# A change to a kernel

A Trainium2 kernel in raw Bass. Each change is traced through the code before it is run; then its result is given, and at the end why.

## The inputs

From the reference program:

~~~python
kernel_name = 'mk_adaln_d1_jaxref_r8_39fba8'
_drawn_inputs = setup_inputs
def setup_inputs(seed: int=0):
    np.random.seed(seed)
    _w = jnp.asarray
    def _L0_attn_setup():
        import jax, jax.numpy as jnp
        import numpy as np
        N_HEADS = 16
        def _alibi_causal_mask(T, n_heads, dtype):
            slopes = (1.0 / jnp.power(2.0, jnp.arange(1, n_heads + 1, dtype=dtype)))[:, None, None]
            idx = jnp.arange(T)
            rel = (idx[None, :] - idx[:, None]).astype(dtype)
            alibi = jnp.tril(rel)
            causal = jnp.where(idx[None, :] > idx[:, None], -jnp.inf, 0.0).astype(dtype)
            return (alibi + causal)[None, :, :] * slopes
        key = jax.random.key(seed)
        ks = jax.random.split(key, 5)
        B, T, C = (2, 256, 128)
        scale = 0.02
        return {'x': jax.random.normal(ks[0], (B, T, C), dtype=jnp.float32), 'W_attn': jax.random.normal(ks[1], (C, 3 * C), dtype=jnp.float32) * scale, 'b_attn': jax.random.normal(ks[2], (3 * C,), dtype=jnp.float32) * scale, 'W_proj': jax.random.normal(ks[3], (C, C), dtype=jnp.float32) * scale, 'b_proj': jax.random.normal(ks[4], (C,), dtype=jnp.float32) * scale}
    _L0_attn_in = _L0_attn_setup()
    def _L0_ffn_setup():
        import jax, jax.numpy as jnp
        import numpy as np
        B, S, D, F_DIM, E, TOPK = (2, 128, 128, 512, 8, 2)
        key = jax.random.key(seed)
        k0, k1, k2, k3 = jax.random.split(key, 4)
        hidden_states = jax.random.normal(k0, (B, S, D), dtype=jnp.float32)
        router_w = jax.random.normal(k1, (E, D), dtype=jnp.float32) * 0.02
        w1 = jax.random.normal(k2, (E, F_DIM, D), dtype=jnp.float32) * 0.02
        w2 = jax.random.normal(k3, (E, D, F_DIM), dtype=jnp.float32) * 0.02
        expert_scale = jnp.ones((E,), dtype=jnp.float32)
        return {'hidden_states': hidden_states, 'router_w': router_w, 'w1': w1, 'w2': w2, 'expert_scale': expert_scale}
    _L0_ffn_in = _L0_ffn_setup()
    _L0_c = _w((lambda *s: np.random.randn(*s).astype(np.float32) * 0.05)(1, 128))
    _L0_wmod = _w((lambda *s: np.random.randn(*s).astype(np.float32) * 0.05)(128, 6 * 128) * 128 ** (-0.5))
    _d = {'L0_attn_x': _L0_attn_in['x'], 'L0_attn_W_attn': _L0_attn_in['W_attn'], 'L0_attn_b_attn': _L0_attn_in['b_attn'], 'L0_attn_W_proj': _L0_attn_in['W_proj'], 'L0_attn_b_proj': _L0_attn_in['b_proj'], 'L0_ffn_router_w': _L0_ffn_in['router_w'], 'L0_ffn_w1': _L0_ffn_in['w1'], 'L0_ffn_w2': _L0_ffn_in['w2'], 'L0_ffn_expert_scale': _L0_ffn_in['expert_scale'], 'L0_c': _L0_c, 'L0_wmod': _L0_wmod}
    _x0 = _d['L0_attn_x']
    _d['L0_attn_x'] = jax.random.normal(jax.random.fold_in(jax.random.key(seed), 1), (1, 2048, 128), dtype=_x0.dtype)
    del _x0
    return _d
def setup_inputs(seed=0):
    import zlib
    import numpy as np
    out = dict(_drawn_inputs(seed))
    spreads = {'L0_ffn_expert_scale': (1.0, 0.6)}
    factors = {'L0_attn_W_attn': 8.0,
     'L0_attn_b_attn': 8.0,
     'L0_attn_W_proj': 8.0,
     'L0_attn_b_proj': 8.0,
     'L0_ffn_router_w': 7.208,
     'L0_ffn_w1': 6.346,
     'L0_ffn_w2': 6.311,
     'L0_c': 5.332,
     'L0_wmod': 5.65}
    for name, (base, spread) in spreads.items():
        noise = np.random.default_rng([zlib.crc32(name.encode()), seed]).standard_normal(out[name].shape)
        drawn = base * np.exp(spread * noise) if base else spread * noise
        out[name] = jnp.asarray(drawn.astype(out[name].dtype))
    for name, factor in factors.items():
        out[name] = (out[name] * factor).astype(out[name].dtype)
    return out
~~~

## The kernel

This version passes the check below. Parts that the changes do not touch are left out, as marked.

~~~python
from contextlib import ExitStack
import numpy as np
import concourse.bass as bass
from concourse import mybir
T, C, H, D = 2048, 128, 16, 8
P = 128
NT = T // P
CW = 512
NC_ = T // CW
TPC = CW // P
HG = 4
G = H // HG
E, F, TOPK = 8, 512, 2
# ... lines 14 to 63 stand in the diff
    return rows_
PLAN = {first: plan(first) for first in (True, False)}
def turns(p, first, last):
# ... lines 67 to 82 left out
PROJECT = {19: 0, 21: 1, 27: 2}
# ... lines 84 to 91 left out
def take(e, s, n):
    e.wait_ge(s, n)
    e.sem_inc(s, -n)
class Own:
# ... lines 96 to 101 left out
    def wait(self, n=None):
        self.e.wait_ge(self.s, self.n if n is None else n)
# ... lines 104 to 107 left out
def build(nc, a):
    fp32, bf16, fp32r = mybir.dt.float32, mybir.dt.bfloat16, mybir.dt.float32r
    ALU, ACT, AX = mybir.AluOpType, mybir.ActivationFunctionType, mybir.AxisListType
    ds = bass.ds
    with ExitStack() as ctx:
        def sb(name, shape, dt=fp32):
            return ctx.enter_context(nc.sbuf_tensor(name, shape, dt))
        def under(name, shape, dt=fp32):
            with nc.sbuf_tensor(name, shape, dt) as t:
                return t
        def sem(name):
# ... lines 119 to 125 stand in the diff
        wproj = sb("wproj_sb", [P, G, C])
        ccol = sb("ccol", [P, 1])
        probs = under("probs", [P, 2, HG, CW])
        hs_lo = sb("hs_lo", [P, 2, FC, CW], fp32r)
        early = probs[:, :, :, :].rearrange("p k h t -> p (k h t)")
# ... lines 131 to 149 left out
        h_hi = sb("h_hi", [P, T], fp32r)
        w1_hi = sb("w1_hi", [P, E * F], fp32r)
        q32 = sb("q32", [P, 2, CW])
        res = sb("res", [P, 2, CW])
# ... lines 154 to 173 stand in the diff
        yT = q32
        yB = res[:, :, :].rearrange("p k (b q) -> p k b q", q=32)
        late = pieces[:, :, :, :, :].rearrange("p a b c t -> p (a b c t)").bitcast(fp32)
# ... lines 177 to 185 left out
        rank = sb("rank", [P, NT, E])
        hot = sb("hot", [P, 2, NT, E])
# ... lines 188 to 209 stand in the diff
        silu_c, silbc_s, mod_ps, gate_s = sem("silu_c"), sem("silbc_s"), sem("mod_ps"), sem("gate_s")
        var_s, rstd_s, xn_s, xT_ps, hT_s = sem("var_s"), sem("rstd_s"), sem("xn_s"), sem("xT_ps"), sem("hT_s")
        qk_ps, v_ps, q32_s, v_s, piece_s = sem("qk_ps"), sem("v_ps"), sem("q32_s"), sem("v_s"), sem("piece_s")
        piece_out = [sem(f"piece_out{c}") for c in range(NC_)]
        aug0_in = [sem(f"aug0_in{c}") for c in range(NC_)]
        aug_in, aug_free, const_in = sem("aug_in"), sem("aug_free"), [sem("const_in0"), sem("const_in1")]
        s1_ready, s1_free = sem("s1_ready"), sem("s1_free")
        nmax_s, nmp_s = sem("nmax_s"), sem("nmp_s")
        s2_ready, exp_done = sem("s2_ready"), sem("exp_done")
# ... lines 219 to 224 stand in the diff
        w2_dve, lo_s, back_s, acc_s = sem("w2_dve"), sem("lo_s"), sem("back_s"), sem("acc_s")
        ct_ps, ct_s, ct_out, cb_used, comb_s = sem("ct_ps"), sem("ct_s"), sem("ct_out"), sem("cb_used"), sem("comb_s")
        cb_in = [sem(f"cb_in{e}") for e in range(E)]
        hhi_s = sem("hhi_s")
        w1_s, hlo_s = sem("w1_s"), sem("hlo_s")
        lg_ps, lg_s, pe_s, d_s, ed_s = sem("lg_ps"), sem("lg_s"), sem("pe_s"), sem("d_s"), sem("ed_s")
        up_ready, hs_ready, y_ready, y_free = (sem(n) for n in ("up_ready", "hs_ready", "y_ready", "y_free"))
# ... lines 232 to 309 stand in the diff
                sp.dma_start(comb_dram[n, :, :].rearrange("n e p -> (n e) p"), combT[:, :]).then_inc(ct_out, 16)
                sp.wait_ge(ct_out, 16 * (k + 1))
            def load_weights(c, first):
                for e in range(E):
                    if not first:
                        take(sp, cb_used, 1)
                    src = comb_dram[ds(c * TPC, TPC), e, :].unsqueeze(0).to_broadcast([P, TPC, P])
                    sp.dma_start(combB[e].rearrange("p (n t) -> p n t", n=TPC), src).then_inc(cb_in[e], 16)
            def store_output(c):
                take(sp, out_s, 1)
                sp.dma_start(o_v[:, ds(c * TPC, TPC), :], x_sb[:, ds(c * TPC, TPC), :]).then_inc(stored, 16)
# ... lines 321 to 331 left out
        def _(pe):
            mm = nc.tensor.matmul
# ... lines 334 to 349 left out
            for c in range(NC_):
# ... lines 351 to 363 left out
                if c == 0:
                    pe.wait_ge(silbc_s, 1)
                    pe.wait_ge(modc_s, 1)
                    for n, m in enumerate((2, 5)):
                        last = mm(b1[:, 3, n * C:(n + 1) * C], silbc[:, :], wmod[:, m * C:(m + 1) * C], start=True, stop=True)
# ... lines 369 to 374 stand in the diff
            def project(c, i):
                if i == 0:
                    pe.wait_ge(yn_s, NC_ * (G - 1) + c + 1)
                    pe.wait_ge(wp_s, 1)
                    if 0 < c < NC_ - 1:
                        pe.wait_ge(x2_s, c)
                t = (TPC * c + i) * P
                for g in range(G):
                    last = mm(banks(c)[0][:, i * C:(i + 1) * C], yn[:, g * T + t:g * T + t + P], wproj[:, g, :], start=(g == 0), stop=(g == G - 1))
                if i == TPC - 1:
                    last.then_inc(pj_ps, 1)
# ... lines 386 to 390 left out
            def logits(c):
# ... lines 392 to 395 left out
                for i in range(TPC):
                    t = (TPC * c + i) * P
                    last = mm(banks(c)[2][:, i * E:(i + 1) * E], hT[:, t:t + P], rwT[:, :], start=True, stop=True)
                last.then_inc(lg_ps, 1)
            def turn_weights(k):
                pe.wait_ge(comb_s, k + 1)
# ... lines 402 to 447 stand in the diff
                        pe.wait_ge(*freed[k])
                def value_products(p):
                    j, kbs = STEPS[p - 1]
                    pe.wait_ge(exp_done, HG * p)
                    if kbs[0] == 0:
                        take(pe, yT_pe, 1)
                    if kbs[0] == TPC * j:
                        take(pe, v_ready, 1)
                    at_ = 0
                    for kb in kbs:
                        w = width(j, kb)
                        for hh in range(HG):
                            ins = mm(pv[32 * hh:32 * hh + 32, CW - w:CW], v_cur[:, kb, hh, :], probs[:, (p - 1) % 2, hh, at_:at_ + w],
                                     start=(kb == 0), stop=(p == START[j + 1]), skip_group_check=True)
                            if hh == 0 and (p - 1 == 0 or (p - 1 - START[3] in (4, 8, 12))):
# ... lines 463 to 468 stand in the diff
                            pass1(TSTART[u + 1] + SETTLE)
# ... lines 470 to 498 stand in the diff
                        for way, do in ((TURN, turn_late), (LOGITS, logits)):
                            if p in way:
                                do(way[p])
                        if p == WEIGHTS_AT:
# ... lines 503 to 523 stand in the diff
            pe.wait_ge(lraw_s, NC_ - 1)
            pe.sem_inc(lo_s, RING1)
            pe.sem_inc(y_free, 2)
# ... lines 527 to 531 left out
            def chunk(t0, number):
                def down(e):
                    pe.wait_ge(lo_s, RING1 + FC * (e + 1))
# ... lines 535 to 571 left out
        def _(dve):
            own = Own(dve, dve_s)
# ... lines 574 to 584 left out
            def scale_tokens(c):
                dve.wait_ge(rstd_s, NC_ + c + 1)
# ... lines 587 to 593 left out
            dve.wait_ge(mod_ps, 1)
            own.inc(nc.vector.tensor_scalar(modc[:, 1:4:2], b1[:, 3, 1:4:2], 1.0, None, ALU.add))
# ... lines 596 to 602 stand in the diff
                dve.wait_ge(v_ps, c + 1)
                nc.vector.tensor_tensor(v_all[:, TPC * c:TPC * (c + 1), :], b1[:, 2, :].rearrange("p (b c) -> p b c", b=TPC),
                                        bv_bc[:, None, :].to_broadcast([P, TPC, C]), ALU.add).then_inc(v_s, 1)
            def gates():
# ... lines 607 to 610 left out
                own.wait()
                own.inc(nc.vector.tensor_tensor(gabs[:, :, :], g_ps, gabs[:, :, :], ALU.max))
                own.wait()
                own.inc(nc.vector.tensor_scalar(gabs[:, :, :], gabs[:, :, :], 0.25, None, ALU.max))
                own.wait()
                nc.vector.scalar_tensor_tensor(gate[:, :, :], gsgn[:, :, :], -1.0, gabs[:, :, :], ALU.add, ALU.mult).then_inc(gate_s, 1)
            for c in range(NC_):
# ... lines 618 to 626 stand in the diff
                    nc.vector.tensor_tensor(pieces[:, c % 2, n, 2, :], res[:, n, :], pieces[:, c % 2, n, 1, :], ALU.subtract).then_inc(piece_s, 1)
                if c < NC_ - 1:
                    biased_values(c)
# ... lines 630 to 636 stand in the diff
                mine.inc(nc.vector.transpose(yB[:, k, :, :].rearrange("p b q -> p (b q)"), yT[:, k, :]))
                mine.wait()
                nc.vector.reciprocal(rl[:, k, :], yB[:, k, :, D]).then_inc(rl_s, 1)
# ... lines 640 to 644 left out
            def group(first, last):
                n_task, at = 0, 0 if first else LEAD
                for p in range(-1, NSTEP):
# ... lines 648 to 654 left out
                    if last:
# ... lines 656 to 658 left out
                                do(way[p])
                        if p == WEIGHTS_AT:
# ... lines 661 to 677 stand in the diff
                            mine.wait()
                            nc.vector.tensor_reduce(nmax[:, j % 2, :, :].rearrange("p r h -> p (r h)"), part[:, j % 2, :, 0:j + 1], AX.X, ALU.max,
                                                    negate=True).then_inc(nmax_s, 1)
                dve.sem_inc(s1_ready, -n_task)
                mine.reset()
            V = nc.vector
            def step(ins):
                own.inc(ins)
                own.wait()
# ... lines 687 to 702 left out
            def route(k, part):
# ... lines 704 to 730 left out
                if part == 3:
# ... lines 732 to 735 left out
                    for b in range(TOPK):
                        step(V.tensor_tensor(hot[:, b, n, :], hot[:, b, n, :], wtop[:, b, n].unsqueeze(2).to_broadcast(wide), ALU.mult))
                    step(V.tensor_tensor(comb[:, n, :], hot[:, 0, n, :], hot[:, 1, n, :], ALU.add))
                    V.tensor_tensor(comb[:, n, :], comb[:, n, :], scale_bc[:, None, :].to_broadcast(wide), ALU.mult).then_inc(comb_s, 1)
            def keep_weights(k):
                dve.wait_ge(ct_ps, k + 1)
# ... lines 742 to 749 stand in the diff
                own.inc(V.tensor_copy(w2_hi[:, n, :], w2T[:, n, :]))
                own.wait()
                V.tensor_tensor(w2_lo[:, n, :], w2T[:, n, :], w2_hi[:, n, :].bitcast(fp32), ALU.subtract).then_inc(w2_dve, 1)
# ... lines 753 to 764 left out
            def chunk(t_last, number):
                def add(e):
# ... lines 767 to 811 left out
        def _(act):
# ... lines 813 to 816 left out
            own = Own(act, act_s)
# ... lines 818 to 859 left out
            def group(first, last):
                n2 = 0
                def turned(u, n2):
                    act.wait_ge(s2_ready, n2)
                    copy = nc.scalar.activation(rows[:, u % 2, :], b2[0:3 * HG, (n2 - 1) % RING2, 0:CW // 2].bitcast(bf16), ACT.Copy)
                    if first and u == 0:
                        own.inc(copy)
                        own.wait()
                        send_rows(act, 0, 0)
                    else:
                        copy.then_inc(rows_s, 1)
                for u in turns(-1, first, last):
                    n2 += 1
                    turned(u, n2)
                for p in range(NSTEP + 1):
                    if p < NSTEP:
                        w = PASS2[p] // HG
                        if p >= 2:
                            act.wait_ge(pv_done, p - 1)
                        for hh in range(HG):
                            n2 += 1
                            act.wait_ge(s2_ready, n2)
                            nc.scalar.activation(probs[:, p % 2, hh, 0:w], b2[:, (n2 - 1) % RING2, 0:w], ACT.Exp).then_inc(exp_done, 1)
                        for u in turns(p, first, last):
                            n2 += 1
                            turned(u, n2)
                    if last and p in TURN:
                        features(TURN[p], 1)
                    if last and p in ROUTE_EXP:
                        route_exp(0, ROUTE_EXP[p])
                    if p in START[1:]:
                        j = START.index(p) - 1
                        act.wait_ge(pv_done, p)
                        nc.scalar.activation(yT[:, j % 2, :], pv[:, :], ACT.Copy).then_inc(yT_dve, 1)
                        nc.scalar.activation(tick[:, 8 + j:9 + j], ident[:, 0:1], ACT.Copy).then_inc(yT_pe, 1)
# ... lines 895 to 902 stand in the diff
                    e, f = divmod(n, FC)
                    if number == 0 and f == 0 and LAST_WAY.get(e) == "turn":
# ... lines 905 to 911 left out
                act.sem_inc(up_ready, -E * FC)
            chunk(0)
            chunk(1)
            with act.Fori(2, NC_):
                chunk(None)
# ... lines 917 to 930 stand in the diff
                pool.wait_ge(var_s, norms[0])
                n = slice(TPC * c, TPC * (c + 1))
                own.inc(nc.gpsimd.tensor_scalar(rstd[:, n], mv[:, n, 1], EPS, None, ALU.add))
                own.wait()
                if setup:
                    own.inc(nc.gpsimd.tensor_tensor(rstd[:, n], rstd[:, n], neg_half[:, 0:TPC], ALU.pow))
                    own.wait()
                    own.inc(nc.gpsimd.tensor_tensor(nmr[:, n], rstd[:, n], mv[:, n, 0], ALU.mult))
                    own.wait()
                    nc.gpsimd.tensor_scalar(nmr[:, n], nmr[:, n], -1.0, None, ALU.mult).then_inc(rstd_s, 1)
                else:
                    nc.gpsimd.tensor_tensor(rstd[:, n], rstd[:, n], neg_half[:, 0:TPC], ALU.pow).then_inc(rstd_s, 1)
# ... lines 943 to 960 stand in the diff
                b = slice(TPC * q, TPC * (q + 1))
                src = v_all[:, b, ds(g * HG * D, HG * D)].rearrange("p b (h d) -> p b h d", d=D)
                nc.gpsimd.tensor_copy(v_cur[:, b, :, 0:D], src).then_inc(v_ready, 1)
# ... lines 964 to 985 left out
            def group(g, first, last):
                for p in range(-1, NSTEP + 1):
                    for u in turns(p, first, last):
                        cut_maxima(u)
                    if p == 1:
                        take(pool, v_used, 1)
                        values(3, g)
                    if last and p in PROJECT:
                        deviation(PROJECT[p])
                    for base, j in NORM_AT:
                        if not (first and j == 3):
                            if p == base + 1:
                                spread(j)
                            if p == base + 3:
                                normal(j, g - 1 if j == 3 else g)
                    for q in range(3):
                        if p == START[3] + TPC * (q + 1) + 1:
                            take(pool, v_used, 1)
                            if not last:
                                values(q, g + 1)
                    if last and p in HIGH:
                        c = HIGH[p]
                        pool.wait_ge(hT_s, NC_ + c + 1)
                        t = slice(CW * c, CW * (c + 1))
                        nc.gpsimd.tensor_copy(h_hi[:, t], hT[:, t]).then_inc(hhi_s, 1)
                    if last and p in W1_AT:
                        e = W1_AT.index(p)
                        if e == 0:
                            pool.wait_ge(late_in, 5 * 16)
                        w = slice(e * F, (e + 1) * F)
                        own.inc(nc.gpsimd.tensor_copy(w1_hi[:, w], w1T[:, w]))
                        own.wait()
# ... lines 1018 to 1025 stand in the diff
            for e in range(2, E):
                n = slice(e * FC, (e + 1) * FC)
                own.inc(nc.gpsimd.tensor_copy(w2_hi[:, n, :], w2T[:, n, :]))
                own.wait()
                nc.gpsimd.tensor_tensor(w2_lo[:, n, :], w2T[:, n, :], w2_hi[:, n, :].bitcast(fp32), ALU.subtract).then_inc(w2_pool, 1)
                if e == 3:
                    deviation(NC_ - 1)
def kernel(L0_attn_x, L0_attn_W_attn, L0_attn_b_attn, L0_attn_W_proj, L0_attn_b_proj, L0_ffn_router_w, L0_ffn_w1, L0_ffn_w2,
# ... lines 1034 to 1039 left out
    wproj = np.zeros((HG, 32, G, C), f32)
    wproj[:, 0:D] = np.asarray(L0_attn_W_proj).reshape(G, HG, D, C).transpose(1, 2, 0, 3)
    wproj[0, D, 0] = np.asarray(L0_attn_b_proj)
    slope = (2.0 ** -np.arange(1, H + 1)).astype(f32)[:, None]
    t = np.arange(T)
    one = np.ones((H, T), f32)
    alibi = np.stack([np.stack([-P * slope * (t // P), one, -slope * (t % P), one]),
                      np.stack([one, P * slope * (t // P), one, slope * (t % P)])]).astype(ml_dtypes.bfloat16)
    q, k = np.arange(P)[:, None], np.arange(P)[None, :]
    mask = np.zeros((P, CW), f32)
# ... lines 1050 to 1076 left out
~~~

## The check

Each version is built for the chip and then run in the instruction-level simulator with its race detector on. The run must end, and the outputs must be finite and agree with the reference within bounds. A version can fail by a data race, a semaphore race, a deadlock, NaN or inf, wrong values, a read of memory that it has not written, or a refusal by the build. The simulator fills memory that was never written with NaN and refuses most reads of bytes that still belong to an earlier tile.

## Change 1, to the kernel above

~~~diff
--- before.py
+++ after.py
@@ -14,50 +14,50 @@
 FC = F // P
 EPS = 1e-5
 BIG = -1e30
-PAIR = 3 * D
-ALIBI0 = 3 * PAIR
-MAX0 = 93
+PAIRS = HG // 2
+HALF = P // 2
+PRODUCTS = 6
+ALIBI0 = PRODUCTS * D
+MAX0 = ALIBI0 + 4
 ROWS1, ROWS2 = MAX0, MAX0 + 3
-PAD0 = 64
 STEPS = [(j, kbs) for j in range(NC_) for kbs in [[kb] for kb in range(TPC * j)] + [[TPC * j], [TPC * j + 1, TPC * j + 3], [TPC * j + 2]]]
 NSTEP = len(STEPS)
 START = [[s[0] for s in STEPS].index(j) for j in range(NC_)] + [NSTEP]
-TASKS = [(j, c, r, hh) for j in range(NC_) for c in range(j + 1) for r in range(TPC) for hh in range(HG)]
-TSTART = [TPC * HG * j * (j + 1) // 2 for j in range(NC_ + 1)]
+TASKS = [(j, c, r, b) for j in range(NC_) for c in range(j + 1) for r in range(TPC) for b in range(PAIRS)]
+TSTART = [TPC * PAIRS * j * (j + 1) // 2 for j in range(NC_ + 1)]
 NTASK = len(TASKS)
-LEAD = 88
-FIRST_LEAD = 14
-SETTLE = 7
-VALUES_AFTER = {True: 2, False: 3}
-SECTION = 4
+LEAD = 44
+FIRST_LEAD = 7
+SETTLE = 4
 RING1, RING2 = 4, 3
+SLOTS = 2
 def width(j, sb):
     return CW - P * max(0, sb - TPC * j)
-OVER = 60
+OVER = 80
 PASS2 = [HG * sum(width(j, kb) for kb in kbs) for j, kbs in STEPS]
 PASS2_END = [sum(PASS2[:p]) for p in range(NSTEP + 1)]
 def task_width(k):
     j, c, r, _ = TASKS[k % NTASK]
     return (r + 1) * P if c == j else CW
 def vector_work(k):
-    return sum(task_width(i) + OVER for i in range(k))
+    return sum(2 * task_width(i) + OVER for i in range(k))
 def plan(first):
     if first:
-        knots = [(PASS2_END[START[j]], vector_work(TSTART[j + 1] + SETTLE + (12 if j else FIRST_LEAD))) for j in range(NC_)]
+        knots = [(PASS2_END[START[j]], vector_work(TSTART[j + 1] + SETTLE + (6 if j else FIRST_LEAD))) for j in range(NC_)]
         knots.append((PASS2_END[NSTEP], vector_work(NTASK + LEAD)))
     else:
         knots = [(0, vector_work(LEAD)), (PASS2_END[NSTEP], vector_work(NTASK + LEAD))]
     k, rows_ = 0 if first else LEAD, []
     for p in range(NSTEP):
         row = []
-        for hh in range(HG):
-            x = PASS2_END[p] + hh * PASS2[p] // HG
+        for b in range(PAIRS):
+            x = PASS2_END[p] + b * PASS2[p] // PAIRS
             for (x0, y0), (x1, y1) in zip(knots, knots[1:]):
                 if x0 <= x <= x1:
                     want = y0 + (y1 - y0) * (x - x0) / (x1 - x0)
             while k < NTASK + LEAD and vector_work(k + 1) <= want:
                 k += 1
-            if p == NSTEP - 1 and hh == HG - 1:
+            if p == NSTEP - 1 and b == PAIRS - 1:
                 k = NTASK + LEAD
             row.append(k)
         rows_.append(row)
@@ -119,7 +119,8 @@
             return ctx.enter_context(nc.semaphore(name))
         x_sb = sb("x_sb", [P, NT, C])
         ident = sb("ident_sb", [P, P])
-        mask = sb("mask_sb", [P, CW])
+        acc = sb("acc", [P, CW])
+        tmp = sb("tmp", [P, CW])[:, :]
         wqkv = sb("wqkv", [P, 3 * C])
         bqk = sb("bqk", [P, 2])
         bv_bc = sb("bv_bc", [P, C])
@@ -154,20 +155,21 @@
         pieces = sb("pieces", [P, 2, 2, 3, CW], bf16)
         v_all = xn
         v_cur = sb("v_cur", [P, NT, HG, 32])
-        q_aug = under("q_aug", [P, 2 * HG * T], bf16)
         w1T = under("w1T_sb", [P, E * F])
         w1_lo = sb("w1_lo", [P, E * F], fp32r)
-        w2_hi = sb("w2_hi", [P, E * FC, C], fp32r)
-        k_aug = under("k_aug", [P, 2 * HG * T], bf16)
         w2T = under("w2T_sb", [P, E * FC, C])
         w2_lo = sb("w2_lo", [P, E * FC, C], fp32r)
+        q_aug = under("q_aug", [P, 2, PAIRS, T], bf16)
+        w2_hi = sb("w2_hi", [P, E * FC, C], fp32r)
+        k_aug = under("k_aug", [P, 2, PAIRS, T], bf16)
         hs_hi = sb("hs_hi", [P, 2, FC, CW], fp32r)
         part = sb("part", [P, 2, TPC * HG, NC_])
-        junk = sb("junk", [P, RING1, CW], bf16)
         nmax = sb("nmax", [P, 2, TPC, HG])
         nres = sb("nres", [P, 2, TPC, HG])
         nmp = sb("nmp", [P, 2, TPC, 3, HG], bf16)
         identb = sb("identb", [P, P], bf16)
+        mask32 = sb("mask_sb", [P, P])
+        maskQ = sb("maskQ", [P, P], bf16)
         maskT = sb("maskT_sb", [P, P], bf16)
         rows = sb("rows", [3 * HG, 2, CW], bf16)
         tick = sb("tick", [P, 32])
@@ -188,22 +190,18 @@
         wtop = sb("wtop", [P, 2, NT])
         comb = sb("comb", [P, NT, E])
         hs = probs
-        acc = mask
-        tmp = junk[:, :, :].rearrange("p a t -> p (a t)").bitcast(fp32)[:, 0:CW]
         combT = sb("combT", [2 * TPC * E, P])
         combB = [yn[:, (e // 2) * T + (e % 2) * CW:(e // 2) * T + (e % 2) * CW + CW] for e in range(E)]
         b1 = ctx.enter_context(nc.psum_tensor("b1", [P, RING1, CW], fp32))
         b2 = ctx.enter_context(nc.psum_tensor("b2", [P, RING2, CW], fp32))
         pv = ctx.enter_context(nc.psum_tensor("pv", [P, CW], fp32))
-        q_dram = nc.dram_tensor("q_scratch", (3, P, 3, T), bf16, kind="Internal").ap()
+        q_dram = nc.dram_tensor("q_scratch", (P, PRODUCTS, T), bf16, kind="Internal").ap()
         comb_dram = nc.dram_tensor("comb_scratch", (NT, E, P), fp32, kind="Internal").ap()
-        k_dram = nc.dram_tensor("k_scratch", (P, 3, T), bf16, kind="Internal").ap()
+        k_dram = nc.dram_tensor("k_scratch", (P, PRODUCTS, T), bf16, kind="Internal").ap()
         x_in = [sem(f"x_in{c}") for c in range(NC_)]
         c_in, wmod_in, w_in, mask_in, late_in = sem("c_in"), sem("wmod_in"), sem("w_in"), sem("mask_in"), sem("late_in")
         res_s, piece2_s = sem("res_s"), sem("piece2_s")
         modc_s, bqk_s, gate_ps = sem("modc_s"), sem("bqk_s"), sem("gate_ps")
-        kpad_set = sem("kpad_set")
-        pad_set = [sem("pad_set0"), sem("pad_set1")]
         dve_s, act_s, pool_s = sem("dve_self"), sem("act_self"), sem("pool_self")
         dve_g, pool_g = sem("dve_group"), sem("pool_group")
         rB_s, rT_s = sem("rB_s"), sem("rT_s")
@@ -219,6 +217,7 @@
         rows_s, rows_in = sem("rows_s"), [sem("rows_in0"), sem("rows_in1")]
         pv_done, yT_pe, yT_dve, rl_s, yn_s = sem("pv_done"), sem("yT_pe"), sem("yT_dve"), sem("rl_s"), sem("yn_s")
         v_used, v_ready = sem("v_used"), sem("v_ready")
+        masks_s = sem("masks_s")
         wp_s, w2_pool = sem("wp_s"), sem("w2_pool")
         pj_ps, x2_s = sem("pj_ps"), sem("x2_s")
         lraw_s = sem("lraw_s")
@@ -232,78 +231,75 @@
         out_s, stored = sem("out_s"), sem("stored")
         x_v = a["x"].rearrange("(n p) c -> p n c", p=P)
         o_v = a["out"].rearrange("(n p) c -> p n c", p=P)
-        qa4 = q_aug[:, :].rearrange("r (b h t) -> r b h t", b=2, h=HG)
-        ka4 = k_aug[:, :].rearrange("r (b h t) -> r b h t", b=2, h=HG)
         block = ctx.enter_context(nc.Block())
         def load_stack(e, g, buf, c0, c1, done):
             t0, t1 = c0 * CW, c1 * CW
-            for i in range(3):
-                src = q_dram[i].rearrange("(h d) j t -> h (d j) t", d=D)
-                e.dma_start(qa4[PAIR * i:PAIR * (i + 1), ds(buf, 1), :, t0:t1].rearrange("r b h t -> r (b h) t"),
-                            src[ds(g * HG, HG), :, t0:t1].rearrange("h r t -> r h t")).then_inc(done, 16)
-                src = k_dram.rearrange("(h d) j t -> h (d j) t", d=D)
-                e.dma_start(ka4[PAIR * i:PAIR * (i + 1), ds(buf, 1), :, t0:t1].rearrange("r b h t -> r (b h) t"),
-                            src[ds(g * HG, HG), :, t0:t1].rearrange("h r t -> r h t")).then_inc(done, 16)
+            for half in range(2):
+                rows_ = slice(HALF * half, HALF * half + ALIBI0)
+                for aug, dram in ((q_aug, q_dram), (k_aug, k_dram)):
+                    src = dram.rearrange("(g b s d) p t -> g s (d p) b t", b=PAIRS, s=2, d=D)
+                    e.dma_start(aug[rows_, buf, :, t0:t1], src[g, half, :, :, t0:t1]).then_inc(done, 16)
         def load_alibi(e, g, buf, done):
-            for k, aug in enumerate((qa4, ka4)):
-                e.dma_start(aug[ALIBI0:ALIBI0 + 4, ds(buf, 1), :, :].rearrange("r b h t -> r (b h) t"),
-                            a["alibi"][k].rearrange("r h t -> r h t")[:, ds(g * HG, HG), :]).then_inc(done, 16)
+            for half in range(2):
+                rows_ = slice(HALF * half + ALIBI0, HALF * half + MAX0)
+                for k, aug in enumerate((q_aug, k_aug)):
+                    src = a["alibi"][k].rearrange("r (g b s) t -> g s r b t", b=PAIRS, s=2)
+                    e.dma_start(aug[rows_, buf, :, :], src[g, half]).then_inc(done, 16)
         def send_rows(e, u, buf):
             t0 = (u % NC_) * CW
             for i in range(3):
-                dst = qa4[MAX0 + i:MAX0 + i + 1, ds(buf, 1), :, t0:t0 + CW]
-                e.dma_start(dst.rearrange("r b h t -> r (b h) t"),
-                            rows[HG * i:HG * (i + 1), u % 2, :]).then_inc(rows_in[u % 2], 16)
+                for half in range(2):
+                    row = HALF * half + MAX0 + i
+                    n = HG * i + PAIRS * half
+                    e.dma_start(q_aug[row:row + 1, buf, :, t0:t0 + CW], rows[n:n + PAIRS, u % 2, :]).then_inc(rows_in[u % 2], 16)
         @block.sync
         def _(sp):
             loads = [(x_sb[:, TPC * c:TPC * (c + 1), :], x_v[:, TPC * c:TPC * (c + 1), :], x_in[c]) for c in range(NC_)]
             loads[1:1] = [(ident[:, :], a["ident"], w_in), (wqkv[:, :], a["wqkv"], w_in), (bqk[:, :], a["bqk"], w_in),
                           (bv_bc[:, :], a["bv"].to_broadcast([P, C]), w_in)]
-            loads += [(mask[:, :], a["mask"], mask_in), (maskT[:, :], a["maskT"], mask_in), (wproj[:, :, :], a["wproj"], mask_in)]
+            loads += [(mask32[:, :], a["mask"][:, CW - P:CW], mask_in), (maskT[:, :], a["maskT"], mask_in), (wproj[:, :, :], a["wproj"], mask_in)]
             for dst, src, done in loads:
                 sp.dma_start(dst, src).then_inc(done, 16)
             def constant_rows(k):
-                sp.wait_ge(pad_set[k], k + 1)
-                sp.wait_ge(kpad_set, 1)
                 load_alibi(sp, k, k, const_in[k])
-                sp.dma_start(ka4[MAX0:MAX0 + 3, k, :, :], a["ones3"]).then_inc(const_in[k], 16)
+                for half in range(2):
+                    sp.dma_start(k_aug[HALF * half + MAX0:HALF * half + ROWS2, k, :, :], a["ones3"][:, 0:PAIRS, :]).then_inc(const_in[k], 16)
             constant_rows(0)
             for c in range(NC_ + 1):
                 if c < NC_:
                     sp.wait_ge(piece_s, 2 * (c + 1))
-                    for i in range(3):
-                        sp.dma_start(q_dram[i, :, 0:3 - i, c * CW:(c + 1) * CW], pieces[:, c % 2, 0, i:3, :]).then_inc(piece_out[c], 16)
-                        if i:
-                            sp.dma_start(q_dram[i, :, 3 - i:3, c * CW:(c + 1) * CW], pieces[:, c % 2, 0, 0:i, :]).then_inc(piece_out[c], 16)
-                    sp.dma_start(k_dram[:, :, c * CW:(c + 1) * CW], pieces[:, c % 2, 1, :, :]).then_inc(piece_out[c], 16)
+                    t = slice(c * CW, (c + 1) * CW)
+                    q_p, k_p = pieces[:, c % 2, 0, :, :], pieces[:, c % 2, 1, :, :]
+                    sp.dma_start(q_dram[:, 0:3, t], q_p[:, 0:1, :].to_broadcast([P, 3, CW])).then_inc(piece_out[c], 16)
+                    sp.dma_start(q_dram[:, 3:5, t], q_p[:, 1:2, :].to_broadcast([P, 2, CW])).then_inc(piece_out[c], 16)
+                    sp.dma_start(q_dram[:, 5:6, t], q_p[:, 2:3, :]).then_inc(piece_out[c], 16)
+                    sp.dma_start(k_dram[:, 0:3, t], k_p).then_inc(piece_out[c], 16)
+                    sp.dma_start(k_dram[:, 3:5, t], k_p[:, 0:2, :]).then_inc(piece_out[c], 16)
+                    sp.dma_start(k_dram[:, 5:6, t], k_p[:, 0:1, :]).then_inc(piece_out[c], 16)
                 if c:
                     sp.wait_ge(piece_out[c - 1], 6 * 16)
                     load_stack(sp, 0, 0, c - 1, c, aug0_in[c - 1])
             def group(g, first, last):
                 for p in range(-1, NSTEP):
-                    if p == 0 and not last:
+                    if p == (START[1] if first else 0) and not last:
                         take(sp, aug_free, 1)
-                        nxt = g + 1
-                        buf = nxt % 2 if first else sp.snap(nxt % 2)
-                        load_stack(sp, nxt, buf, 0, NC_, aug_in)
+                        load_stack(sp, g + 1, (g + 1) % 2, 0, NC_, aug_in)
                         if not first:
-                            load_alibi(sp, nxt, buf, aug_in)
+                            load_alibi(sp, g + 1, (g + 1) % 2, aug_in)
                     for u in turns(p, first, last):
                         if first and u == 0:
                             continue
                         take(sp, rows_s, 1)
-                        gu = g + u // NC_
-                        send_rows(sp, u, gu % 2 if isinstance(gu, int) else sp.snap(gu % 2))
+                        send_rows(sp, u, (g + u // NC_) % 2)
             constant_rows(1)
             for dst, src in ((rwT[:, :], a["rwT"]), (tri8[:, :, :], a["tri8"]), (scale_bc[:, :], a["scale"].to_broadcast([P, E]))):
                 sp.dma_start(dst, src).then_inc(late_in, 16)
             group(0, True, False)
-            with sp.Fori(1, G - 1) as g:
-                group(g, False, False)
-            take(sp, aug_free, 1)
+            group(1, False, False)
             for dst, src in ((w1T[:, :], a["w1T"]), (w2T[:, :, :], a["w2T"])):
                 sp.dma_start(dst, src).then_inc(late_in, 16)
-            group(G - 1, False, True)
+            group(2, False, False)
+            group(3, False, True)
             def store_weights(k):
                 sp.wait_ge(ct_s, k + 1)
                 n = slice(2 * TPC * k, 2 * TPC * (k + 1))
@@ -369,6 +365,7 @@
                     last.then_inc(gate_ps, 1)
             pe.wait_ge(gate_s, 1)
             pe.wait_ge(mask_in, 3 * 16)
+            pe.wait_ge(masks_s, 1)
             pe.sem_inc(yT_pe, 1)
             def banks(c):
                 return (b1[:, 0, :], b1[:, 1, :], b1[:, 2, :]) if c < NC_ - 1 else (pv[:, :], b2[:, 2, :], pv[:, :])
@@ -402,46 +399,52 @@
                 out = b1[:, 3, :] if k == 0 else pv[:, :]
                 nc.tensor.transpose(out[0:2 * TPC * E, 0:P], comb[:, 2 * TPC * k:2 * TPC * (k + 1), :], ident[:, :]).then_inc(ct_ps, 1)
             def group(g, first, last):
-                cur = 0 if first else 1 if last else pe.snap(g % 2)
-                nxt = 1 if first else None if last else pe.snap(1 - cur)
                 n_task = [0]
                 at = [0 if first else LEAD]
                 freed = []
                 n_exp = [0]
-                def stack(aug, n, buf, hh, t, w):
-                    if isinstance(buf, int):
-                        return aug[0:n, buf, hh, t:t + w]
-                    return aug[0:n, ds(buf, 1), hh, t:t + w].rearrange("r b t -> r (b t)")
+                def mask_out(banks_, at_, table):
+                    for turn_ in range(2):
+                        for half in range(2):
+                            k = slice(HALF * (half ^ turn_), HALF * (half ^ turn_) + HALF)
+                            ins = mm(banks_[half][:, at_:at_ + P], identb[k, :], table[k, :], start=False, stop=True, skip_group_check=True)
+                    return ins
                 def pass1(upto):
                     while at[0] < upto:
                         k = at[0]
-                        j, c, r, hh = TASKS[k % NTASK]
-                        off = cur if k < NTASK else nxt
+                        j, c, r, b = TASKS[k % NTASK]
+                        buf = (g + k // NTASK) % 2
                         if first and k < NTASK and k == TSTART[j]:
-                            pe.wait_ge(aug0_in[j], 6 * 16)
+                            pe.wait_ge(aug0_in[j], 4 * 16)
                         if first and k == 0:
-                            pe.wait_ge(const_in[0], 3 * 16)
+                            pe.wait_ge(const_in[0], 6 * 16)
                         if k == NTASK:
-                            take(pe, aug_in, (6 if first else 8) * 16)
+                            take(pe, aug_in, (4 if first else 8) * 16)
                             if first:
-                                pe.wait_ge(const_in[1], 3 * 16)
+                                pe.wait_ge(const_in[1], 6 * 16)
                         n_task[0] += 1
                         pe.wait_ge(s1_free, n_task[0])
                         w = (r + 1) * P if c == j else CW
-                        mm(b1[:, k % RING1, 0:w], stack(qa4, ROWS1, off, hh, j * CW + r * P, P), stack(ka4, ROWS1, off, hh, c * CW, w),
-                           start=True, stop=True).then_inc(s1_ready, 1)
+                        pair = [b1[:, 2 * (k % SLOTS) + half, :] for half in range(2)]
+                        for half in range(2):
+                            n = slice(HALF * half, HALF * half + ROWS1)
+                            t = j * CW + r * P
+                            ins = mm(pair[half][:, 0:w], q_aug[n, buf, b, t:t + P], k_aug[n, buf, b, c * CW:c * CW + w], start=True, stop=True)
+                        if c == j:
+                            ins = mask_out(pair, r * P, maskQ)
+                        ins.then_inc(s1_ready, 1)
                         at[0] += 1
                 def turn(u):
                     take(pe, nmp_s, 1)
                     slot = len(freed) % RING2
-                    wait_slot()
+                    wait_slot(0)
                     out = b2[0:3 * HG, slot, 0:CW // 2].bitcast(bf16)
                     for i in range(TPC):
                         last_ = nc.tensor.transpose(out[:, i * P:(i + 1) * P], nmp[:, u % 2, i, :, :], identb[:, :])
                     last_.then_inc(s2_ready, 1)
                     freed.append(None)
-                def wait_slot():
-                    k = len(freed) - RING2
+                def wait_slot(ahead):
+                    k = len(freed) + ahead - RING2
                     if k >= 0:
                         if freed[k] is None:
                             k += 1
@@ -463,6 +466,26 @@
                                 ins.then_inc(v_used, 1)
                         at_ += w
                     ins.then_inc(pv_done, 1)
+                def scores(p, b):
+                    j, kbs = STEPS[p]
+                    for half in range(2):
+                        wait_slot(half)
+                    pair = [b2[:, (len(freed) + half) % RING2, :] for half in range(2)]
+                    at_ = 0
+                    for kb in kbs:
+                        w = width(j, kb)
+                        done = []
+                        for half in range(2):
+                            n = slice(HALF * half, HALF * half + ROWS2)
+                            done.append(mm(pair[half][:, at_:at_ + w], k_aug[n, g % 2, b, kb * P:kb * P + P], q_aug[n, g % 2, b, (j + 1) * CW - w:(j + 1) * CW],
+                                           start=True, stop=True))
+                        if kb >= TPC * j:
+                            done = [mask_out(pair, at_, maskT)]
+                        at_ += w
+                    done[-1].then_inc(s2_ready, 2)
+                    for half in range(2):
+                        n_exp[0] += 1
+                        freed.append((exp_done, n_exp[0]))
                 def step(p):
                     if p == 0:
                         for u in turns(-1, first, last):
@@ -470,29 +493,19 @@
                             turn(u)
                     if p < NSTEP:
                         j, kbs = STEPS[p]
-                        for hh in range(HG):
-                            pass1(min(PLAN[first][p][hh], NTASK) if last else PLAN[first][p][hh])
-                            if p == START[j] and hh == 0:
-                                take(pe, rows_in[j % 2], 3 * 16)
-                            wait_slot()
-                            bank, at_ = b2[:, len(freed) % RING2, :], 0
-                            for kb in kbs:
-                                w, diag = width(j, kb), kb >= TPC * j
-                                ins = mm(bank[:, at_:at_ + w], stack(ka4, ROWS2, cur, hh, kb * P, P), stack(qa4, ROWS2, cur, hh, (j + 1) * CW - w, w),
-                                         start=True, stop=True)
-                                if diag:
-                                    ins = mm(bank[:, at_:at_ + P], identb[:, :], maskT[:, :], start=False, stop=True, skip_group_check=True)
-                                at_ += w
-                            ins.then_inc(s2_ready, 1)
-                            n_exp[0] += 1
-                            freed.append((exp_done, n_exp[0]))
+                        for b in range(PAIRS):
+                            pass1(min(PLAN[first][p][b], NTASK) if last else PLAN[first][p][b])
+                            if p == START[j] and b == 0:
+                                take(pe, rows_in[j % 2], 6 * 16)
+                            scores(p, b)
                             if last and p in PROJECT:
-                                if p == min(PROJECT) and hh == 0:
+                                if p == min(PROJECT) and b == 0:
                                     assert at[0] == NTASK
-                                    pe.wait_ge(s1_free, n_task[0] + RING1)
-                                project(PROJECT[p], hh)
-                            if p >= 1 and hh == VALUES_AFTER[last]:
-                                value_products(p)
+                                    pe.wait_ge(s1_free, n_task[0] + SLOTS)
+                                for half in range(2):
+                                    project(PROJECT[p], 2 * b + half)
+                        if p >= 1:
+                            value_products(p)
                         for u in turns(p, first, last):
                             turn(u)
                     if last:
@@ -503,21 +516,17 @@
                             turn_weights(0)
                     if p == NSTEP:
                         value_products(p)
-                for p0 in range(0, NSTEP + 1, SECTION):
-                    with ExitStack() as part_:
-                        if not (first or last):
-                            part_.enter_context(pe.Fori(0, 1))
-                        for p in range(p0, min(p0 + SECTION, NSTEP + 1)):
-                            step(p)
+                for p in range(NSTEP + 1):
+                    step(p)
                 pe.sem_inc(s1_free, -n_task[0])
                 pe.sem_inc(exp_done, -n_exp[0])
             pe.sem_inc(aug_free, 1)
             group(0, True, False)
             pe.sem_inc(aug_free, 1)
-            with pe.Fori(1, G - 1) as g:
-                group(g, False, False)
-                pe.sem_inc(aug_free, 1)
-            group(G - 1, False, True)
+            group(1, False, False)
+            pe.sem_inc(aug_free, 1)
+            group(2, False, False)
+            group(3, False, True)
             pe.wait_ge(late_in, 5 * 16)
             pe.wait_ge(w1_s, E)
             pe.wait_ge(hlo_s, NC_ - 1)
@@ -596,7 +605,6 @@
             nc.vector.tensor_copy(modc[:, 0:4:2], b1[:, 3, 0:4:2]).then_inc(modc_s, 1)
             dve.wait_ge(w_in, 4 * 16)
             nc.vector.tensor_scalar(bqk[:, 0:1], bqk[:, 0:1], D ** -0.5, None, ALU.mult).then_inc(bqk_s, 1)
-            nc.vector.memset(k_aug[PAD0:ROWS2, 0:HG * T].bitcast(mybir.dt.uint32), 0).then_inc(kpad_set, 1)
             statistics(2, True)
             statistics(3, True)
             def biased_values(c):
@@ -618,9 +626,8 @@
                 for n in range(2):
                     dve.wait_ge(q32_s, 2 * c + n + 1)
                     nc.vector.tensor_tensor(res[:, n, :], q32[:, n, :], pieces[:, c % 2, n, 0, :], ALU.subtract).then_inc(res_s, 1)
-                    if c == NC_ - 1:
-                        dve.sem_inc(s1_free, 1)
                 if c == NC_ - 1:
+                    dve.sem_inc(s1_free, 1)
                     biased_values(c)
                 for n in range(2):
                     dve.wait_ge(piece2_s, 2 * c + n + 1)
@@ -630,7 +637,7 @@
                 if c == 0:
                     gates()
             dve.wait_ge(v_s, NC_)
-            dve.sem_inc(s1_free, RING1 - 2)
+            dve.sem_inc(s1_free, 1)
             def norm_a(j):
                 take(dve, yT_dve, 1)
                 k = j % 2
@@ -661,17 +668,13 @@
                             keep_weights(0)
                     while at < upto:
                         k = at % NTASK
-                        j, c, r, hh = TASKS[k]
+                        j, c, r, b = TASKS[k]
                         n_task += 1
                         dve.wait_ge(s1_ready, n_task)
-                        dst = part[:, j % 2, r * HG + hh, c:c + 1]
-                        if c == j:
-                            w = (r + 1) * P
-                            nc.vector.tensor_tensor_reduce(out=junk[:, k % RING1, 0:w], in0=b1[:, k % RING1, 0:w], in1=mask[:, CW - w:CW],
-                                                           scale=1.0, scalar=3 * BIG, op0=ALU.add, op1=ALU.max,
-                                                           accum_out=dst).then_inc(s1_free, 1)
-                        else:
-                            nc.vector.tensor_reduce(dst, b1[:, k % RING1, :], AX.X, ALU.max).then_inc(s1_free, 1)
+                        w = (r + 1) * P if c == j else CW
+                        slot = 2 * (k % SLOTS)
+                        dst = part[:, j % 2, :, c].rearrange("p (r s b) -> p r s b", s=2, b=PAIRS)[:, r, :, b]
+                        nc.vector.tensor_reduce(dst, b1[:, slot:slot + 2, 0:w], AX.X, ALU.max).then_inc(s1_free, 1)
                         at += 1
                         if k + 1 == TSTART[j + 1]:
                             mine.inc(nc.vector.memset(tick[:, 0:1], 0.0))
@@ -742,8 +745,8 @@
                 V.tensor_copy(combT[:, :], (b1[:, 3, :] if k == 0 else pv[:, :])[0:2 * TPC * E, 0:P]).then_inc(ct_s, 1)
             dve.wait_ge(mask_in, 3 * 16)
             group(True, False)
-            with dve.Fori(1, G - 1):
-                group(False, False)
+            group(False, False)
+            group(False, False)
             group(False, True)
             def split_w2(e):
                 n = slice(e * FC, (e + 1) * FC)
@@ -895,8 +898,8 @@
                 act.sem_inc(s2_ready, -n2)
                 act.sem_inc(pv_done, -NSTEP)
             group(True, False)
-            with act.Fori(1, G - 1):
-                group(False, False)
+            group(False, False)
+            group(False, False)
             group(False, True)
             def chunk(number):
                 for n in range(E * FC):
@@ -917,14 +920,6 @@
         @block.gpsimd
         def _(pool):
             own = Own(pool, pool_s)
-            u32 = mybir.dt.uint32
-            half = HG * T
-            def clear_pads(k):
-                pool.wait_ge(rstd_s, norms[0])
-                own.wait()
-                for aug in (q_aug, k_aug)[:k + 1]:
-                    nc.gpsimd.memset(aug[PAD0:ROWS2, k * half:(k + 1) * half].bitcast(u32), 0).then_inc(pad_set[k], 1)
-                pool.wait_ge(pad_set[k], k + 1)
             norms = [0]
             def deviation(c, setup=False):
                 norms[0] += 1
@@ -943,18 +938,18 @@
             own.inc(nc.gpsimd.memset(neg_half[:, :], -0.5))
             deviation(0, True)
             deviation(1, True)
-            clear_pads(0)
             pool.wait_ge(w_in, 4 * 16)
             own.inc(nc.gpsimd.tensor_copy(identb[:, :], ident[:, :]))
+            own.wait()
+            pool.wait_ge(mask_in, 3 * 16)
+            nc.gpsimd.tensor_copy(maskQ[:, :], mask32[:, :]).then_inc(masks_s, 1)
             deviation(2, True)
             deviation(3, True)
             own.inc(nc.gpsimd.memset(v_cur[:, :, :, :], 0.0))
             own.wait()
             own.inc(nc.gpsimd.memset(v_cur[:, :, :, D:2 * D], 1.0))
             pool.wait_ge(v_s, NC_)
-            clear_pads(1)
             pool.wait_ge(gate_s, 1)
-            pool.wait_ge(mask_in, 3 * 16)
             nc.gpsimd.tensor_tensor(wproj[:, :, :], wproj[:, :, :], gate[:, 0:1, :].to_broadcast([P, G, C]), ALU.mult).then_inc(wp_s, 1)
             own.wait()
             def values(q, g):
@@ -1018,8 +1013,8 @@
                         nc.gpsimd.tensor_tensor(w1_lo[:, w], w1T[:, w], w1_hi[:, w].bitcast(fp32), ALU.subtract).then_inc(w1_s, 1)
                 mine.reset()
             group(0, True, False)
-            with pool.Fori(1, G - 1) as g:
-                group(g, False, False)
+            group(1, False, False)
+            group(2, False, False)
             group(G - 1, False, True)
             spread(3)
             normal(3, G - 1)
~~~

### Trace

1. The hunks in order.
- Constants: ALIBI0=48, MAX0=52, ROWS1=52, ROWS2=55. Tasks cover head pairs (NTASK 80), with LEAD 44 and SLOTS 2; the plan has two entries per step.
- Buffers: `acc` and `tmp` get own space; `mask` and `junk` go; `mask32` and `maskQ` are new; `q_aug`/`k_aug` shrink to 16 KiB and lie under `w2_hi`/`hs_hi`. The DRAM scratches get six products.
- Semaphores: pad semaphores go, `masks_s` is new.
- SP: new loads, alibi, rows, pieces; the loop is unrolled.
- PE: row halves at 0 and 64, `mask_out`, `scores`, pair slots, unrolled groups.
- DVE: pad memset gone, s1_free credits 1+1, one reduce over two banks.
- ACT, Pool: unrolled; pads gone, `maskQ` copy added.

2. Overlays. `w1T` and `w1_lo` share 16 KiB, and `w2T` and `w2_lo` share 16 KiB; no aug buffer is over them now. `q_aug` is 2·2·2048·2 = 16 KiB, exactly `w2_hi`; `k_aug` is exactly `hs_hi`. Does the loss of SP's extra `take(sp, aug_free, 1)` before the w1T/w2T loads matter? Their bytes have no earlier user, so no order is needed. `w2_hi` and `hs_hi` formerly lay on buffer 1, the one group 3 reads, so their writers already had to follow group 3's scores. Buffer 0 was last read in group 2. Space falls: +4 KiB −6 KiB +0.75 KiB.

3. aug_free. Increments stand before group 0, after 0 and after 1: three. Takes are in groups 0, 1, 2: three. The load of group 2 into buffer 0 follows PE's group 0, whose last `value_products` waits exp_done for all steps, hence all scores. Lead tasks read the other buffer. Order holds.

4. DMA counts.
- `load_stack`: 2 halves × 2 = 4, matching `4 * 16`.
- `load_alibi`: 4, so aug_in 8·16 outside group 0.
- const_in: 4+2 = 6, matching.
- `send_rows`: 3·2 = 6, matching `6 * 16`.
- Pieces: six DMAs, matching `piece_out ... 6 * 16`.

5. Contents. q products are q0,q0,q0,q1,q1,q2; k products k0,k1,k2,k0,k1,k0. The (d p) merge has stride T on both sides, 48 rows, same order. Dropped terms are q1k2, q2k1, q2k2, far below bf16 leading pieces. Rows 48–51 are alibi, 52–54 ones on k and maxima on q. Are unwritten rows read now that the pads are gone? Reads stop at row 52 (pass 1) or 55 (pass 2) of each half, all written, so the memsets are not missed.

6. Head order. Loads use h = 4g+2b+s. Scores go b=0 (s=0,1), then b=1, so ACT's hh = 2b+s, agreeing with `v_cur`. Maxima go to `part` as r·4+2s+b. The transpose keeps that, and `n = HG * i + PAIRS * half` picks s=half with both b, sent to q_aug's b dimension. The two orders differ, but each consumer uses its own consistently.

7. Plan. TSTART is 0, 8, 24, 48, 80. The assert at p=19, b=0 needs 80 tasks. Widths sum to 34816, so vector_work(80)=69632+6400=76032. vector_work(44)=2·18176+3520=39872. Pass 2 fraction is 9216/17408=0.529, giving 39872+40252=80124, above 76032. The assert holds. The bodies of `turns` and DVE's `upto` are left out, so how they index the shorter plan rows is not visible.

8. s1 ring. Slot 0 is banks 0–1, slot 1 banks 2–3. First credit comes after both q32_s waits at c=3, so banks 0–1 are drained; the second after `dve.wait_ge(v_s, NC_)`, covering bank 2; bank 3's gates were read at c=0. Task 1 waits 1, task 2 waits 2, task 3 needs the first reduce. At projection, `n_task[0] + SLOTS` means every reduce is done. The reduce reads [P,2,w] across two banks; the Trainium skill lists reading multiple PSUM banks with one instruction as allowed. Output is [P,2] SBUF fp32.

9. s2 ring, three slots. With L entries, pair b=0 waits entries L−3 and L−2; b=1 waits L−1 and L. Entry L is exp 0 of this step, which needs this step's b=0 scores, issued before b=1, and from p=2 on pv_done p−1, issued in the previous step. No cycle. Could a `None` followed by another `None` break `k += 1`? TSTART, SETTLE and LEAD all roughly halve, so turns keep their spacing; the ahead=1 case meets `None` at len−2 only after two adjacent turns, which the earlier per-head ring also could not take. `then_inc(s2_ready, 2)` matches two ACT waits; turns add one. Value products wait HG·p, four exps per step: still right. The increment of two is the one unusual form here; the skill's general line speaks of compute increments of 1. The wait arithmetic itself is exact.

10. `mask_out`. Does one bank receive row tiles 0 and 64 at once? Order: T0→bank A, T1→B, then T1→A, T0→B. T1→A must follow T1→B on the same rows, which started after the equally long T0→A. A following score T0→A sits behind T0→B, which started after T1→A. The TensorE skill page states matmuls start and end in program order, so the increment on the last covers all. Accumulation: the score's start=True sets the columns; masks without it add. The next kb's start=True clears bits but not data, and the earlier mask is already added. The sum of the two 64-row identity halves gives the table exactly once.

11. New tables. `maskQ` is written after mask_in 48 and after own.wait for `identb`; PE waits `masks_s`. The mask loads have no dependency, so Pool's earlier wait cannot hang. The removed `clear_pads` waits protected only the pads; later deviations keep their own.

12. Late start of group 1's load at p=3: earlier takes of rows_s depend only on turns that PE issues before `k == NTASK`. No hang.

13. Weighing: no fault found. The riskiest access is two row tiles adding into one bank, closed by the order `half ^ turn_`. Residual doubt lies with that conflict rule in the checker and the increment of two. The forecast is a pass.

Verdict before the run: it passes the check (chance of passing: 80 in 100).

### Result

The version failed with a data race.

~~~text
PsumBankConflict: PSUM bank conflict (core 0): PE WRITE(b1) and the earlier PE WRITE(b1) both use PSUM bank 0, partitions 0-31, and nothing orders them: the earlier instruction is PE instruction #49 and engine PE is only synchronized with PE instructions through #42. PSUM collision: two Tensor Engine matmuls from different row tiles (stationary operands at SBUF partitions 0 and 64, tiling mode 64x128) write the same PSUM bank quadrant (partitions 0-127 and 0-127) without ordering. The PE array runs different row tiles of one tiling mode concurrently; on trn2 this is NRT error 1004 (PSUM_COLLISION) at 4 or more fp32 columns per matmul and silently wrong sums at 1-2 columns.
Prior Instruction I-483 :  PE Matmult out=[dt.float32@b1_set:[[2048, 128], [1, 128]]] in=[dt.bfloat16@maskQ_set:[[128, 64], [1, 128]], dt.bfloat16@identb_set:[[128, 64], [1, 128]]] start_tensor_calc=False stop_tensor_calc=True tile_size=(64, 128) tile_position=(0, 0) 
Current Instruction I-485 :  PE Matmult out=[dt.float32@b1_set:[[2048, 128], [1, 128]]] in=[dt.bfloat16@maskQ_set+8192:[[128, 64], [1, 128]], dt.bfloat16@identb_set+8192:[[128, 64], [1, 128]]] start_tensor_calc=False stop_tensor_calc=True tile_size=(64, 128) tile_position=(64, 0) 
~~~

## Trying a fix

The message names two mask matmuls in `b1` bank 0: I-483 (PE #49) at tile position (0, 0), and the current I-485 at (64, 0). In `mask_out`, turn 0 writes bank 0 from rows 0-63 and bank 1 from rows 64-127; turn 1 swaps them through `half ^ turn_`. I-483 is turn 0's write to bank 0 and I-485 turn 1's. PE is synchronised only through #42, so queue order does not separate these row tiles. The change introduced the crossing with its half-row masks. A repair can keep distinct row tiles of one mode out of a bank, or put a wait or an explicit drain between them. One 128-row identity matmul per bank does the former, gives the same sum and needs neither a wait nor swapped tables. `scores` calls the same helper for `b2`, so this mends both uses.

~~~diff
--- before.py
+++ after.py
@@ -405,8 +405,6 @@
                 n_exp = [0]
                 def mask_out(banks_, at_, table):
-                    for turn_ in range(2):
-                        for half in range(2):
-                            k = slice(HALF * (half ^ turn_), HALF * (half ^ turn_) + HALF)
-                            ins = mm(banks_[half][:, at_:at_ + P], identb[k, :], table[k, :], start=False, stop=True, skip_group_check=True)
+                    for bank in banks_:
+                        ins = mm(bank[:, at_:at_ + P], identb[:, :], table[:, :], start=False, stop=True, skip_group_check=True)
                     return ins
                 def pass1(upto):
~~~

Each score pair keeps one 64-row tile per bank, and each mask uses all 128 rows, so no two row tiles of one mode meet unsynchronised. The last mask still carries the increment, leaving every count and the space unchanged. The remaining risk is that the checker also rejects a change from 64-row to 128-row mode in a bank, though its message limits the conflict to one mode. A later ring or value fault may also have been hidden. A pass is likelier. Chance of passing: 77 in 100.

The patched version passed the check.

The pass confirms that one full-height mask per bank closes the reported conflict and that the checker accepts 64-row scores followed by a 128-row mask in both rings; the patched version was not run on a chip. The patch cures the fault. It gives up running half-height masks side by side but keeps paired scores and banks. The shared helper leaves no second printed place to mend.

## Why change 1 failed

The Trainium skill's PSUM page decides the case: different row tiles may not write one bank at the same time, and software must order them. Before the change, scores and pass 2's `identb[:, :]` masks all started at partition 0, and DVE added pass 1's mask, so no second row tile wrote a score bank. A chip is exposed too: the page reports error 1004 for such overlaps at four or more columns.

The trace in hindsight. Step 10 reached the place and asked the right question, then closed it wrongly. It claimed that T1→A "must follow T1→B on the same rows, which started after the equally long T0→A". That is a timing argument through a third instruction, not an ordering: the Trainium skill's TensorE page shows matmuls of different row tiles running concurrently, with starts about 4 ns apart. The same kind of argument was used for the following score T0→A behind T0→B, and it orders that score after T1→A no better.

Printed code was enough to see two row tiles reach one bank with no semaphore between. The trace was right that `then_inc` on the last matmul covers completion for the reader, but that does not keep the earlier matmuls' writes apart.

Step 13 then wrongly called this access "closed by the order `half ^ turn_`". The DMA counts in step 4 and the plan arithmetic in step 7 hold, and the patched version showed no second fault.

To carry over. When a matmul is split into row tiles of 32 or 64 rows, list for each PSUM bank which row tiles write it. Two different row tiles of one tiling mode on one bank and quadrant need explicit ordering, separate banks or quadrants, or one full-height matmul in their place as here; queue order and equal durations do not supply that ordering.
